# A change to a kernel

A Trainium2 kernel in Tile for eight cores. Each change is traced through the code before it is run; then its result is given, and at the end why.

## The reference

~~~python
import numpy as np
import jax
import jax.numpy as jnp
def _softmax(x, axis=-1):
    return jax.nn.softmax(x, axis=axis)
def _gelu(x):
    return jax.nn.gelu(x, approximate=True)
def _silu(x):
    return jax.nn.silu(x)
def _sigmoid(x):
    return jax.nn.sigmoid(x)
def _layernorm(x, axis=-1, eps=1e-05):
    m = jnp.mean(x, axis=axis, keepdims=True)
    v = jnp.var(x, axis=axis, keepdims=True)
    return (x - m) / jnp.sqrt(v + eps)
def _scatter_add(tgt, idx, src, axis=0):
    return tgt.at[idx].add(src)
def _segment_sum(src, seg, n):
    return jax.ops.segment_sum(src, seg, n)
kernel_name = 'mk_prb_d1_jaxref_r8_21286a'
def setup_float32(seed: int=0):
    np.random.seed(seed)
    _w = jnp.asarray
    def _L0_attn_setup():
        import jax, jax.numpy as jnp
        import numpy as np
        import math
        N_HEAD = 16
        N_EMBD = 128
        HEAD_DIM = N_EMBD // N_HEAD
        ROPE_BASE = 10000.0
        def _rope_cos_sin(T, dh, dtype):
            inv_freq = 1.0 / ROPE_BASE ** (jnp.arange(0, dh, 2, dtype=jnp.float32) / dh)
            freqs = jnp.arange(T, dtype=jnp.float32)[:, None] * inv_freq[None, :]
            cos = jnp.repeat(jnp.cos(freqs), 2, axis=-1).astype(dtype)
            sin = jnp.repeat(jnp.sin(freqs), 2, axis=-1).astype(dtype)
            return (cos, sin)
        def _apply_rope(x, cos, sin):
            x_even = x[..., ::2]
            x_odd = x[..., 1::2]
            x_rot = jnp.stack((-x_odd, x_even), axis=-1).reshape(x.shape)
            return x * cos + x_rot * sin
        key = jax.random.key(0)
        k1, k2, k3 = jax.random.split(key, 3)
        B, T, C = (2, 256, N_EMBD)
        x = jax.random.normal(k1, (B, T, C), dtype=jnp.float32)
        Wqkv = jax.random.normal(k2, (C, 3 * C), dtype=jnp.float32) * (1.0 / math.sqrt(C))
        Wproj = jax.random.normal(k3, (C, C), dtype=jnp.float32) * (1.0 / math.sqrt(C))
        return {'x': x, 'Wqkv': Wqkv, 'Wproj': Wproj}
    _L0_attn_in = _L0_attn_setup()
    def _L0_ffn_setup():
        import jax, jax.numpy as jnp
        import numpy as np
        B, T, D = (2, 256, 128)
        DCD = 512
        RET = 128
        NEXP = 512
        NKEYS = 64
        H = 4
        KPH = 8
        key = jax.random.key(0)
        ks = jax.random.split(key, 10)
        s = lambda k, shape, scale: jax.random.normal(k, shape, jnp.float32) * scale
        return {'hidden_states': jax.random.normal(ks[0], (B, T, D), jnp.float32), 'Wg': s(ks[1], (D, DCD), 0.02), 'bg': jnp.zeros((DCD,), jnp.float32), 'Wu': s(ks[2], (D, DCD), 0.02), 'bu': jnp.zeros((DCD,), jnp.float32), 'Wd': s(ks[3], (DCD, D), 0.02), 'bd': jnp.zeros((D,), jnp.float32), 'Wq': s(ks[4], (D, RET * H), 0.02), 'keys': s(ks[5], (H, NKEYS, 2, RET // 2), 0.02), 'down_embed': s(ks[6], (NEXP, D), 0.02), 'up_embed': s(ks[7], (NEXP, D), 0.02)}
    _L0_ffn_in = _L0_ffn_setup()
    _d = {'L0_attn_x': _L0_attn_in['x'], 'L0_attn_Wqkv': _L0_attn_in['Wqkv'], 'L0_attn_Wproj': _L0_attn_in['Wproj'], 'L0_ffn_Wg': _L0_ffn_in['Wg'], 'L0_ffn_bg': _L0_ffn_in['bg'], 'L0_ffn_Wu': _L0_ffn_in['Wu'], 'L0_ffn_bu': _L0_ffn_in['bu'], 'L0_ffn_Wd': _L0_ffn_in['Wd'], 'L0_ffn_bd': _L0_ffn_in['bd'], 'L0_ffn_Wq': _L0_ffn_in['Wq'], 'L0_ffn_keys': _L0_ffn_in['keys'], 'L0_ffn_down_embed': _L0_ffn_in['down_embed'], 'L0_ffn_up_embed': _L0_ffn_in['up_embed']}
    _x0 = _d['L0_attn_x']
    _d['L0_attn_x'] = jax.random.normal(jax.random.fold_in(jax.random.key(0), 1), (4, 1024, 128), dtype=_x0.dtype)
    del _x0
    return _d
def reference_float32(L0_attn_x, L0_attn_Wqkv, L0_attn_Wproj, L0_ffn_Wg, L0_ffn_bg, L0_ffn_Wu, L0_ffn_bu, L0_ffn_Wd, L0_ffn_bd, L0_ffn_Wq, L0_ffn_keys, L0_ffn_down_embed, L0_ffn_up_embed):
    def _L0_attn_ref(x, Wqkv, Wproj):
        import jax, jax.numpy as jnp
        import numpy as np
        import math
        N_HEAD = 16
        N_EMBD = 128
        HEAD_DIM = N_EMBD // N_HEAD
        ROPE_BASE = 10000.0
        def _rope_cos_sin(T, dh, dtype):
            inv_freq = 1.0 / ROPE_BASE ** (jnp.arange(0, dh, 2, dtype=jnp.float32) / dh)
            freqs = jnp.arange(T, dtype=jnp.float32)[:, None] * inv_freq[None, :]
            cos = jnp.repeat(jnp.cos(freqs), 2, axis=-1).astype(dtype)
            sin = jnp.repeat(jnp.sin(freqs), 2, axis=-1).astype(dtype)
            return (cos, sin)
        def _apply_rope(x, cos, sin):
            x_even = x[..., ::2]
            x_odd = x[..., 1::2]
            x_rot = jnp.stack((-x_odd, x_even), axis=-1).reshape(x.shape)
            return x * cos + x_rot * sin
        B, T, C = x.shape
        H, Dh = (N_HEAD, HEAD_DIM)
        qkv = x @ Wqkv
        q, k, v = jnp.split(qkv, 3, axis=-1)
        Q = q.reshape(B, T, H, Dh).transpose(0, 2, 1, 3)
        K = k.reshape(B, T, H, Dh).transpose(0, 2, 1, 3)
        V = v.reshape(B, T, H, Dh).transpose(0, 2, 1, 3)
        cos, sin = _rope_cos_sin(T, Dh, x.dtype)
        Q = _apply_rope(Q, cos, sin)
        K = _apply_rope(K, cos, sin)
        scores = jnp.einsum('bhqd,bhkd->bhqk', Q, K) / math.sqrt(Dh)
        causal = jnp.tril(jnp.ones((T, T), dtype=bool))
        scores = jnp.where(causal, scores, jnp.finfo(scores.dtype).min)
        attn = jax.nn.softmax(scores, axis=-1)
        y = jnp.einsum('bhqk,bhkd->bhqd', attn, V)
        y = y.transpose(0, 2, 1, 3).reshape(B, T, C)
        return y @ Wproj
    def _L0_ffn_ref(hidden_states, Wg, bg, Wu, bu, Wd, bd, Wq, keys, down_embed, up_embed):
        import jax, jax.numpy as jnp
        import numpy as np
        B, T, D = (2, 256, 128)
        DCD = 512
        RET = 128
        NEXP = 512
        NKEYS = 64
        H = 4
        KPH = 8
        b, t, d = hidden_states.shape
        q = (hidden_states @ Wq).reshape(b, t, 2, H, RET // 2)
        sim = jnp.einsum('btphn,hkpn->pbthk', q, keys)
        sc, ix = jax.lax.top_k(sim, KPH)
        sx, sy = (sc[0], sc[1])
        ixx, ixy = (ix[0], ix[1])
        all_sc = (sx[..., :, None] + sy[..., None, :]).reshape(b, t, H, KPH * KPH)
        all_ix = (ixx[..., :, None] * NKEYS + ixy[..., None, :]).reshape(b, t, H, KPH * KPH)
        scores, pk = jax.lax.top_k(all_sc, KPH)
        idx = jnp.take_along_axis(all_ix, pk, axis=-1)
        de = down_embed[idx]
        ue = up_embed[idx]
        w = jnp.einsum('btd,bthkd->bthk', hidden_states, de)
        w = jax.nn.silu(w) * jax.nn.softmax(scores, axis=-1)
        experts_states = jnp.einsum('bthk,bthkd->btd', w, ue)
        mlp = jax.nn.silu(hidden_states @ Wg + bg) * (hidden_states @ Wu + bu) @ Wd + bd
        return mlp + experts_states
    x = L0_attn_x
    xn = _layernorm(x, axis=-1)
    x = x + _L0_attn_ref(xn, L0_attn_Wqkv, L0_attn_Wproj) + _L0_ffn_ref(xn, L0_ffn_Wg, L0_ffn_bg, L0_ffn_Wu, L0_ffn_bu, L0_ffn_Wd, L0_ffn_bd, L0_ffn_Wq, L0_ffn_keys, L0_ffn_down_embed, L0_ffn_up_embed)
    return x
_drawn_inputs = setup_float32
def setup_float32(seed=0):
    import zlib
    import numpy as np
    out = dict(_drawn_inputs(seed))
    spreads = {'L0_ffn_bg': (0.0, 0.8), 'L0_ffn_bu': (0.0, 0.8), 'L0_ffn_bd': (0.0, 0.1)}
    factors = {'L0_ffn_Wg': 4.415,
     'L0_ffn_Wu': 4.352,
     'L0_ffn_Wd': 3.952,
     'L0_ffn_Wq': 8.0,
     'L0_ffn_keys': 8.0,
     'L0_ffn_down_embed': 7.042,
     'L0_ffn_up_embed': 7.631}
    for name, (base, spread) in spreads.items():
        noise = np.random.default_rng([zlib.crc32(name.encode()), seed]).standard_normal(out[name].shape)
        drawn = base * np.exp(spread * noise) if base else spread * noise
        out[name] = jnp.asarray(drawn.astype(out[name].dtype))
    for name, factor in factors.items():
        out[name] = (out[name] * factor).astype(out[name].dtype)
    return out
def setup_inputs():
    return {k: jnp.asarray(v).astype(jnp.bfloat16) for k, v in setup_float32(0).items()}
def reference(**inputs):
    out = reference_float32(**{k: v.astype(jnp.float32) for k, v in inputs.items()})
    return jax.tree.map(lambda v: v.astype(jnp.bfloat16), out)
~~~

## The kernel

This version passes the check below. Parts that the changes do not touch are left out, as marked.

~~~python
import numpy as np
import ml_dtypes
import concourse.bass as bass
import concourse.tile as tile
from concourse import mybir
BF = mybir.dt.bfloat16
F32 = mybir.dt.float32
I32 = mybir.dt.int32
ALU = mybir.AluOpType
ACTF = mybir.ActivationFunctionType
AX = mybir.AxisListType
ET = mybir.EngineType
NH, DH, C = 16, 8, 128
T = 1024
NKT = 8
SCALE = 1.0 / float(np.sqrt(8.0))
LIMIT = 75.0 * float(np.sqrt(8.0))
ORDER = """
rm0 ht0 r0:V qab se0 ht2 q2 ht3 se2 ka1 q1 g1 se3 g2 k11 sg1 kab ht1 qr sg2 g0 k02 g3 qz3:P se1 um2 k01 sg3 vm1
qz0:V sg0 vm0 k0 etab um3 u2 qz1:P sc0 u3 sc1 v0:A v1:V rm1 ex0 kb1 r1:V qz2:P k12 e0m0 ex1 sc2 gds0:V e0v0 sc3
ex2 k1:P e0m1 pv0_0 pv1_0 ex3 e0v1 pv1_1 sc4 e0p0:P ysl0 pv2_0 xb:P e10 pv2_1 sc5 ex4 pr0:V gds1:P um1 e0p1:V
p80 ex5 pv0_1 sc6 u1 e0m2 ex6 t0a0:V sc7 z0 um0 t0b0 rz0 t0c0 e11 exn0:P u0 sc8 ex7 E03:P pv6_0 pv6_1 pv3_0
t0d0 pv4_0 pv5_0 e0v2 pv3_1 pv5_1 ex8 pv4_1 pr1:P sc9 pv7_0 pv7_1 E01:P ex9 sc10 thr0 p81 e0p2:P t1b0 pv8_0 W03
E00:P ex10 sc11 z1 pv8_1 t1c0:V pv9_0 rz1 e12 W01 pv9_1 E02:P sc12 ex11 t0a1:V W00 pr2:P e0m3 ex12 sc13 t0b1
W02 ex13 e0v3 sc14 wr0 ex14 sc15 pv13_0 pv13_1 pv11_0 pv11_1 t0c1 ex15 pv12_0 p82 e0p3:P sc16 gT0 t0d1 ex16
exn1:V z2 sc17 thr1 E11:P rz2 A0 pv12_1 pv15_0 pv15_1 pv10_0 ex17 pv10_1 gds2:V sc18 E10:P t1b1 W11 pv16_0
pv16_1 ex18 pv14_0 sc19 t1c1:V po0 E12:P W10 ex19 sc20 ffn0 gdn exn2:P E13:P W12 ex20 sc21 gdv t2a0 E22:P e13
pv19_0 thr2 sc22 W13 ex21 pv18_0 t2b0 pr3:P pv18_1 gdp W22 ex22 pv20_0 sc23 wr1 p83 E23:P flag sc24 z3 ex23 gT1
rz3 E21:P W23 pv20_1 pv17_0 pv17_1 ex24 pv19_1 sc25 A1 exn3:P pv14_1 E20:P ex25 t0a2:V sc26 thr3 t0b2 po1 W21
E33:P ex26 sc27 W20 pv24_0 pv24_1 E30:P pv22_0 ex27 pv25_0 ffn1 sc28 W33 t2a1 pv25_1 pv26_0 wr2 ex28 pv26_1
t2b1 sc29 W30 E31:P gT2 ex29 t0c2 sc30 t0d2 E32:P pv28_0 A2 pv22_1 pv23_0 pv21_0 ex30 pv21_1 sc31 W31 pv29_0
t1b2 pv27_0 ex31 W32 pv27_1 sc32 po2 wr3 t1c2:A ex32 sc33 ffn2 pv30_0 pv30_1 pv31_0 t2a2 pv31_1 ex33 pv23_1
t2b2 sc34 pv32_0 gT3 ex34 sc35 A3 pv33_0 pv33_1 pv32_1 ex35 pv28_1 pv34_0 pv34_1 po3 pv35_0 pv35_1 ffn3 pv29_1
t0a3:A gd_if t0b3 t0c3 t0d3 t1a3 t1b3 t1c3:V t2a3 t2b3 sendA sendB
"""
def input_shard_spec():
    return {"L0_attn_x": (("core_a", "core_b"), None, None)}
def _tables():
    bf = ml_dtypes.bfloat16
    hm = (np.arange(128)[:, None] // DH == np.arange(NH)[None, :]).astype(np.float32)
    hm8 = (np.arange(128)[:, None] % 64 // DH == np.arange(8)[None, :]).astype(np.float32)
    cmask = np.where(np.arange(128)[:, None] <= 2 * np.arange(64)[None, :] + 1, 0.0, -30000.0).astype(np.float32)
    con = np.concatenate([np.eye(128, dtype=np.float32), hm, hm8, cmask], axis=1)
    inv = 1.0 / 10000.0 ** (np.arange(0, DH, 2, dtype=np.float32) / DH)
    fr = np.arange(T, dtype=np.float32)[None, :] * inv[:, None]
    cos = np.tile(np.repeat(np.cos(fr), 2, axis=0), (NH, 1))
    sin = np.tile(np.repeat(np.sin(fr), 2, axis=0), (NH, 1))
    rope = np.stack([cos, sin], axis=1)
    par = np.repeat(np.array([[0.0], [1.0]], np.float32), NH, axis=1)
    return con.astype(bf), rope.astype(bf), par.astype(bf)
def kernel(tc: tile.TileContext, ins: dict, outs: list) -> None:
    nc = tc.nc
# ... lines 53 to 57 left out
    eng = {ET.PE, ET.Activation, ET.DVE, ET.Pool, ET.SP}
    with (
        tc.sbuf_pool(name="const", bufs=1) as cp,
        tc.sbuf_pool(name="work", bufs=2) as wp,
        tc.sbuf_pool(name="pp", bufs=10) as ppool,
        tc.psum_pool(name="sc", bufs=2) as scp,
        tc.psum_pool(name="ya", bufs=2) as yap,
        tc.psum_pool(name="ms", bufs=2) as msp,
        tc.manual_schedule(engines=eng),
    ):
        x_sb = cp.tile([128, NKT, C], BF, name="x_sb")
        xv = ins["L0_attn_x"][0].rearrange("(p kt) c -> p kt c", kt=NKT)
        nc.sync.dma_start(out=x_sb[:, 0:4, :], in_=xv[:, 0:4, :])
        nc.scalar.dma_start(out=x_sb[:, 4:8, :], in_=xv[:, 4:8, :])
        con = cp.tile([128, 200 + NH], BF, name="con")
        nc.sync.dma_start(out=con[:], in_=con_d[:])
        ident = con[:, 0:128]
        hm = con[:, 128 : 128 + NH]
        hm8 = con[:, 128 + NH : 136 + NH]
        cmask = con[:, 136 + NH : 200 + NH]
        wqkv = cp.tile([128, 384], BF, name="wqkv")
        nc.sync.dma_start(out=wqkv[:], in_=ins["L0_attn_Wqkv"][:, :])
        down = cp.tile([128, 4, 128], BF, name="down")
        nc.sync.dma_start(out=down[:], in_=ins["L0_ffn_down_embed"].rearrange("(p a) d -> p a d", a=4))
        wq = cp.tile([128, 512], BF, name="wq")
        nc.sync.dma_start(out=wq[:], in_=ins["L0_ffn_Wq"][:, :])
        rope = cp.tile([128, 2, T], BF, name="rope")
        nc.sync.dma_start(out=rope[:], in_=rope_d[:])
        keys = cp.tile([128, 2, 128], BF, name="keys")
        nc.sync.dma_start(out=keys[:], in_=ins["L0_ffn_keys"].rearrange("h k p n -> (h k) (p n)").rearrange("(a r) f -> r a f", a=2))
        wg = cp.tile([128, 512], BF, name="wg")
        nc.sync.dma_start(out=wg[:], in_=ins["L0_ffn_Wg"][:, :])
        bgu = cp.tile([128, 8], BF, name="bgu")
        nc.sync.dma_start(out=bgu[:, 0:4], in_=ins["L0_ffn_bg"].rearrange("(p a) -> p a", a=4))
        nc.sync.dma_start(out=bgu[:, 4:8], in_=ins["L0_ffn_bu"].rearrange("(p a) -> p a", a=4))
        wu = cp.tile([128, 512], BF, name="wu")
        nc.sync.dma_start(out=wu[:], in_=ins["L0_ffn_Wu"][:, :])
        wd = cp.tile([128, 4, 128], BF, name="wd")
        nc.sync.dma_start(out=wd[:], in_=ins["L0_ffn_Wd"].rearrange("(p a) d -> p a d", a=4))
        up = cp.tile([128, 4, 128], BF, name="up")
        nc.sync.dma_start(out=up[:], in_=ins["L0_ffn_up_embed"].rearrange("(p a) d -> p a d", a=4))
        par_sp = nc.sync.partition_id() % 2
        par_act = nc.scalar.partition_id() % 2
        par_dve = nc.vector.partition_id() % 2
        parow = cp.tile([1, NH], BF, name="parow")
        nc.sync.dma_start(out=parow[:], in_=par_d[bass.ds(par_sp, 1)])
        xo = cp.tile([128, 4, C], BF, name="xo")
        xov = ins["L0_attn_x"][0].rearrange("(g p two) c -> two p g c", two=2, p=128)
        nc.sync.dma_start(out=xo[:], in_=xov[bass.ds(par_sp, 1)].rearrange("o p g c -> (o p) g c"))
        wproj = cp.tile([128, 128], BF, name="wproj")
        nc.sync.dma_start(out=wproj[:], in_=ins["L0_attn_Wproj"][:, :])
        bd = cp.tile([128, 128], BF, name="bd")
        nc.sync.dma_start(out=bd[:], in_=ins["L0_ffn_bd"][:].unsqueeze(0).to_broadcast([128, 128]))
        wz = cp.tile([128, 512], BF, name="wz")
        nc.gpsimd.memset(wz[:], 0.0)
        eps = cp.tile([128, 1], F32, name="eps")
        nc.gpsimd.memset(eps[:], 1e-5)
        xnT = cp.tile([128, T + 8], BF, name="xnT")
        nc.gpsimd.memset(xnT[:, 0:1], 0.0)
        vaug = cp.tile([128, NKT, NH, 9], BF, name="vaug")
        nc.gpsimd.memset(vaug[:, :, :, 8:9], 1.0)
        pz = [cp.tile([128, NH, 128], BF, name=f"pz{i}") for i in range(2)]
        ones = cp.tile([128, 128], BF, name="ones")
        nc.gpsimd.memset(ones[:], 1.0)
        wrot = cp.tile([128, 256], BF, name="wrot")
        hmx = cp.tile([128, 8, 128], BF, name="hmx")
        dact = cp.tile([128, 1], F32, name="dact")
        nc.scalar.activation(out=dact[:], in_=eps[:], func=ACTF.Sqrt)
        dummy = scp.tile([128, 512], F32, name="dummy", tag="sc")
        def heat(n):
            for _ in range(n):
                nc.tensor.matmul(dummy[:], lhsT=wz[:, 0:128], rhs=wz[:], start=True, stop=True)
        st = cp.tile([128, NKT, 6], F32, name="st")
        mv = cp.tile([128, NKT, 2], F32, name="mv")
        sd = cp.tile([128, NKT], F32, name="sd")
        rstd = cp.tile([128, NKT], F32, name="rstd")
        xn = cp.tile([128, NKT, C], BF, name="xn")
        downT = cp.tile([128, 4, 128], BF, name="downT")
        wqT = cp.tile([128, 4, 128], BF, name="wqT")
        keysT = cp.tile([128, 256], BF, name="keysT")
        wqs = cp.tile([128, 4, 128], BF, name="wqs")
        wqk = cp.tile([128, 512], BF, name="wqk")
        bcol = cp.tile([128, 8], F32, name="bcol")
        def bst(kt):
            nc.vector.bn_stats(out=st[:, kt, :], in_=x_sb[:, kt, :])
        def bag(kt):
            nc.vector.bn_aggr(out=mv[:, kt, :], in_=st[:, kt, :])
        def sq(hf):
            ks = slice(hf * 4, hf * 4 + 4)
            nc.scalar.activation(out=sd[:, ks], in_=mv[:, ks, 1], func=ACTF.Sqrt, bias=eps[:])
        def rcp(hf):
            ks = slice(hf * 4, hf * 4 + 4)
            nc.vector.reciprocal(out=rstd[:, ks], in_=sd[:, ks])
        def norm(kt, e):
            e.tensor_scalar(out=xn[:, kt, :], in0=x_sb[:, kt, :], scalar1=mv[:, kt, 0:1], scalar2=rstd[:, kt : kt + 1], op0=ALU.subtract, op1=ALU.mult)
        heat(6)
        wv2 = wqkv[:, 0:256].rearrange("p (i two) -> p i two", two=2)
        wr2 = wrot[:].rearrange("p (i two) -> p i two", two=2)
        nc.gpsimd.tensor_scalar(out=wr2[:, :, 0], in0=wv2[:, :, 1], scalar1=-1.0, scalar2=None, op0=ALU.mult)
        nc.gpsimd.tensor_copy(out=wr2[:, :, 1], in_=wv2[:, :, 0])
        for kt in range(4):
            bst(kt)
        for kt in range(4):
# ... lines 161 to 167 left out
        for kt in range(4, 8):
            bag(kt)
        norm(3, nc.gpsimd)
        pd = msp.tile([128, 4, 128], BF, name="pd", tag="ms")
# ... lines 172 to 186 left out
        pts = [yap.tile([128, 4, 128], BF, name="pt", tag="ya") for _ in range(2)]
        for kt in (0, 1, 2, 3):
            nc.tensor.transpose(out=pts[0][:, kt, :], in_=xn[:, kt, :], identity=ident)
        heat(1)
        for kt in (4, 5, 6, 7):
            nc.tensor.transpose(out=pts[1][:, kt % 4, :], in_=xn[:, kt, :], identity=ident)
        pk = msp.tile([128, 2, 128], BF, name="pk", tag="ms")
        for a in range(2):
            nc.tensor.transpose(out=pk[:, a, :], in_=keys[:, a, :], identity=ident)
        pw = scp.tile([128, 4, 128], BF, name="pw", tag="sc")
# ... lines 197 to 214 left out
        act = cp.tile([128, 4, 512], BF, name="act")
        se = cp.tile([128, 4, 512], BF, name="se")
        rq = rope[:].rearrange("c s (i two) -> c s i two", two=2)
        q1 = wp.tile([128, 512], BF, name="q1")
        q2 = wp.tile([128, 512], BF, name="q2")
        qr = cp.tile([128, 512], BF, name="qr")
        k1 = wp.tile([128, 1024], BF, name="k1")
        k2 = wp.tile([128, 1024], BF, name="k2")
        kT = cp.tile([128, T], BF, name="kT")
        qz = cp.tile([128, 8, 512], BF, name="qz")
# ... lines 225 to 228 left out
        def do_ht(c):
            ph = msp.tile([128, 512], F32, name="ph", tag="ms")
            nc.tensor.matmul(ph[:], lhsT=downT[:, c, :], rhs=xoT, start=True, stop=True)
            nc.scalar.activation(out=se[:, c, :], in_=ph[:], func=ACTF.Silu)
        def do_g(c):
            pg = msp.tile([128, 512], F32, name="pg", tag="ms")
            nc.tensor.matmul(pg[:], lhsT=wg4[:, c, :], rhs=xoT, start=True, stop=True)
            sg = cp.tile([128, 512], BF, name=f"sg{c}")
            nc.scalar.activation(out=sg[:], in_=pg[:], func=ACTF.Silu, bias=bcol[:, c : c + 1])
            sgs[c] = sg
        def u_mm(c):
            pus[c] = msp.tile([128, 512], F32, name="pu", tag="ms")
            nc.tensor.matmul(pus[c][:], lhsT=wu4[:, c, :], rhs=xoT, start=True, stop=True)
        def u_ev(c):
            nc.vector.scalar_tensor_tensor(out=act[:, c, :], in0=pus[c][:], scalar=bcol[:, 4 + c : 5 + c], in1=sgs[c][:], op0=ALU.add, op1=ALU.mult)
        def do_qz(g, e):
            s = slice(g * 128, g * 128 + 128)
            e.tensor_tensor(out=qz[:, :, s], in0=qr[:, s].unsqueeze(1).to_broadcast([128, 8, 128]), in1=hmx[:], op=ALU.mult)
        def k_mm(hf, ka, kb):
            s = slice(hf * 512, hf * 512 + 512)
            nc.tensor.matmul(ka, lhsT=wqkv[:, 128:256], rhs=xnT[:, s], start=True, stop=True)
            nc.tensor.matmul(kb, lhsT=wrot[:, 128:256], rhs=xnT[:, s], start=True, stop=True)
        def k_rope(hf, ka, kb):
            s = slice(hf * 512, hf * 512 + 512)
            nc.vector.tensor_tensor(out=k1[:, s], in0=ka, in1=rope[:, 0, s], op=ALU.mult)
            nc.vector.tensor_tensor(out=k2[:, s], in0=kb, in1=rope[:, 1, s], op=ALU.mult)
            nc.vector.tensor_tensor(out=kT[:, s], in0=k1[:, s], in1=k2[:, s], op=ALU.add)
        def v_mm(hf, pv):
            for j in range(4):
                kt = hf * 4 + j
                nc.tensor.matmul(pv[:, j, :, :].rearrange("p h d -> p (h d)"), lhsT=xnT[:, kt * 128 : kt * 128 + 128], rhs=wqkv[:, 256:384], start=True, stop=True)
        def v_ev(e, hf, pv):
            cpy(e, vaug[:, hf * 4 : hf * 4 + 4, :, 0:8], pv[:])
        xb = cp.tile([128, 4, C], F32, name="xb")
        def do_xb(e):
            e.tensor_tensor(out=xb[:], in0=xo[:], in1=bd[:].unsqueeze(1).to_broadcast([128, 4, 128]), op=ALU.add)
        ffn = cp.tile([128, 4, C], F32, name="ffn")
        S = [dict() for _ in range(4)]
        def xo_g(g):
            return xnT[:, g * 256 : g * 256 + 256].rearrange("c (i two) -> c i two", two=2)[:, :, 1]
        def e0(g):
            d = S[g]
            sim = msp.tile([128, 8, 64], F32, name="sim", tag="ms")
            nc.tensor.matmul(sim[:].rearrange("p a b -> p (a b)"), lhsT=xo_g(g), rhs=wqk[:], start=True, stop=True)
            d["sim"] = sim
        def e0v(g):
            d = S[g]
            sim = d["sim"]
            mx = cp.tile([128, 8, 8], F32, name=f"mx{g}")
            for i in range(8):
                nc.vector.max(out=mx[:, i, :], in_=sim[:, i, :])
            cen = cp.tile([128, 352], F32, name=f"cen{g}")
            mxb = mx[:, :, 0:1]
            nc.vector.tensor_tensor(out=cen[:, 0:256].rearrange("p (h k) -> p h k", h=4), in0=sim[:, 4:8, :], in1=mxb[:, 4:8].to_broadcast([128, 4, 64]), op=ALU.subtract)
            nc.vector.tensor_tensor(out=cen[:, 256:288].rearrange("p (h k) -> p h k", h=4), in0=sim[:, 0:4, 0:8], in1=mxb[:, 0:4].to_broadcast([128, 4, 8]), op=ALU.subtract)
            d["cen"], d["mx"] = cen, mx
        def e0p(e, g):
            mx, cen = S[g]["mx"], S[g]["cen"]
            e.tensor_tensor(out=cen[:, 288:352].rearrange("p (h k) -> p h k", h=8), in0=mx[:], in1=mx[:, :, 0:1].to_broadcast([128, 8, 8]), op=ALU.subtract)
        def e1(g):
            d = S[g]
            ex = cp.tile([128, 352], F32, name=f"ex{g}")
            nc.scalar.activation(out=ex[:], in_=d["cen"][:], func=ACTF.Exp)
            d["ey"] = ex[:, 0:256].rearrange("p (h k) -> p h k", h=4)
            d["e8"] = ex[:, 256:288].rearrange("p (h k) -> p h k", h=4)
            d["et"] = ex[:, 288:352].rearrange("p (h k) -> p h k", h=8)
        def e2a(e, g):
            d = S[g]
            pr = cp.tile([128, 4, 8, 8], F32, name=f"pr{g}")
            e.tensor_tensor(out=pr[:], in0=d["et"][:, 0:4, :].unsqueeze(3).to_broadcast([128, 4, 8, 8]), in1=d["et"][:, 4:8, :].unsqueeze(2).to_broadcast([128, 4, 8, 8]), op=ALU.mult)
            d["pr"] = pr
        def e2b(g):
            d = S[g]
            p8 = cp.tile([128, 4, 8], F32, name=f"p8{g}")
            for h in range(4):
                nc.vector.max(out=p8[:, h, :], in_=d["pr"][:, h, :, :].rearrange("p a b -> p (a b)"))
            d["p8"] = p8
        def e2c(g):
            d = S[g]
            z = cp.tile([128, 4], F32, name=f"z{g}")
            nc.vector.tensor_reduce(out=z[:], in_=d["p8"][:], axis=AX.X, op=ALU.add)
            d["z"] = z
        def e2d(g):
            d = S[g]
            rz = cp.tile([128, 4], F32, name=f"rz{g}")
            nc.vector.reciprocal(out=rz[:], in_=d["z"][:])
            d["rz"] = rz
        def e2e(e, g):
            d = S[g]
            exn = cp.tile([128, 4, 8], F32, name=f"exn{g}")
            e.tensor_tensor(out=exn[:], in0=d["e8"], in1=d["rz"][:].unsqueeze(2).to_broadcast([128, 4, 8]), op=ALU.mult)
            d["exn"] = exn
            d["E"] = cp.tile([128, 4, 8, 64], F32, name=f"E{g}")
            d["W"] = cp.tile([128, 4, 512], BF, name=f"W{g}")
            d["ws"] = cp.tile([128, 4], F32, name=f"ws{g}")
        def e2t(g):
            d = S[g]
            thr = cp.tile([128, 4], F32, name=f"thr{g}")
            nc.vector.scalar_tensor_tensor(out=thr[:], in0=d["p8"][:, :, 7], scalar=1.0 - 2.0**-20, in1=d["rz"][:], op0=ALU.mult, op1=ALU.mult)
            d["thr"] = thr
        def e3(e, g, h):
            d = S[g]
            e.tensor_tensor(out=d["E"][:, h], in0=d["ey"][:, h, :].unsqueeze(1).to_broadcast([128, 8, 64]), in1=d["exn"][:, h, :].unsqueeze(2).to_broadcast([128, 8, 64]), op=ALU.mult)
        def e4(g, h):
            d = S[g]
            e2_ = d["E"][:, h].rearrange("p a b -> p (a b)")
            nc.vector.scalar_tensor_tensor(out=d["W"][:, h, :], in0=e2_, scalar=d["thr"][:, h : h + 1], in1=e2_, op0=ALU.is_ge, op1=ALU.mult, accum_out=d["ws"][:, h : h + 1])
        def e4r(g):
            d = S[g]
            wt = cp.tile([128, 4], F32, name=f"wt{g}")
            nc.gpsimd.tensor_scalar(out=wt[:], in0=d["ws"][:], scalar1=-1.0, scalar2=1.0, op0=ALU.mult, op1=ALU.add)
            nc.gpsimd.tensor_tensor(out=d["W"][:, :, 511], in0=d["W"][:, :, 511], in1=wt[:], op=ALU.add)
        def e5(g):
            d = S[g]
            W4 = d["W"][:].rearrange("p h (m a) -> p h a m", a=4)
            gT = [msp.tile([128, 4, 64], F32, name="gT", tag="ms") for _ in range(2)]
            for c in range(4):
                for h in range(4):
                    for r in range(2):
                        rs_ = slice(r * 64, r * 64 + 64)
                        nc.tensor.matmul(gT[r][:, c, :], lhsT=W4[rs_, h, c, :], rhs=con[rs_, r * 64 : r * 64 + 64], start=(h == 0), stop=(h == 3))
            d["gT"] = gT
        def e5a(g):
            d = S[g]
            A = cp.tile([128, 4, 128], BF, name=f"A{g}")
            for r in range(2):
                o = g * 128 + r * 64
                nc.vector.tensor_tensor(out=A[:, :, r * 64 : r * 64 + 64], in0=d["gT"][r][:], in1=se[:, :, o : o + 64], op=ALU.mult)
            d["A"] = A
        def e6(g):
            d = S[g]
            tsl = slice(g * 128, g * 128 + 128)
            po = msp.tile([128, 128], F32, name="po", tag="ms")
            for c in range(4):
                nc.tensor.matmul(po[:], lhsT=act[:, c, tsl], rhs=wd[:, c, :], start=(c == 0), stop=False)
            for c in range(4):
                nc.tensor.matmul(po[:], lhsT=d["A"][:, c, :], rhs=up[:, c, :], start=False, stop=(c == 3))
            d["po"] = po
        def e6a(g):
            nc.vector.tensor_tensor(out=ffn[:, g, :], in0=S[g]["po"][:], in1=xb[:, g, :], op=ALU.add)
        ysl = cp.tile([128, 4, NH, DH], BF, name="ysl")
        flag = cp.tile([128, 1], I32, name="flag")
        G = {}
        sqk = cp.tile([128, T + 512], BF, name="sqk")
        def gd_pool():
            nc.gpsimd.memset(ysl[:, 3], 0.0)
        def gd_sq(e, i):
            if i < 2:
                src = kT[:, i * 512 : i * 512 + 512]
            else:
                src = qr[:]
            e.tensor_tensor(out=sqk[:, i * 512 : i * 512 + 512], in0=src, in1=src, op=ALU.mult)
        def gd_n():
            G["pn"] = msp.tile([128, 12, NH], F32, name="pn", tag="ms")
            for b in range(12):
                nc.tensor.matmul(G["pn"][:, b, :], lhsT=sqk[:, b * 128 : b * 128 + 128], rhs=hm, start=True, stop=True)
        def gd_v():
            mxn = cp.tile([128, 1], F32, name="mxn")
            nc.vector.tensor_reduce(out=mxn[:], in_=G["pn"][:].rearrange("p b h -> p (b h)"), axis=AX.X, op=ALU.max)
            vio = cp.tile([128, 1], BF, name="vio")
            nc.vector.tensor_scalar(out=vio[:], in0=mxn[:], scalar1=LIMIT, scalar2=None, op0=ALU.is_gt)
            G["vio"] = vio
        def gd_s():
            G["ps"] = msp.tile([128, 1], F32, name="ps", tag="ms")
            nc.tensor.matmul(G["ps"][:], lhsT=ones[:], rhs=G["vio"][:], start=True, stop=True)
        def gd_f():
            nc.vector.tensor_scalar(out=flag[:], in0=G["ps"][:], scalar1=0.5, scalar2=None, op0=ALU.is_gt)
        resA = cp.tile([128, 3, C], BF, name="resA")
        resB = cp.tile([128, C], BF, name="resB")
        def gd_if():
            rv = nc.values_load(flag[0:1, 0:1], engines=[ET.PE, ET.Activation, ET.DVE, ET.Pool, ET.SP], min_val=0, max_val=1)
            with tc.If(rv > 0):
                cm = cp.tile([128, 256], BF, name="cm")
                nc.gpsimd.memset(cm[:], 0.0)
                nc.gpsimd.affine_select(out=cm[:], in_=cm[:], pattern=[[-1, 256]], compare_op=ALU.is_ge, fill=-1e30, base=1, channel_multiplier=2)
                pad = cp.tile([1, NH], BF, name="pad")
                nc.gpsimd.tensor_scalar(out=pad[:], in0=parow[:], scalar1=1e30, scalar2=-1e30, op0=ALU.mult, op1=ALU.add)
                on1 = cp.tile([1, 128], BF, name="on1")
                nc.gpsimd.memset(on1[:], 1.0)
                with tc.For_i(0, NH, 1) as h:
                    qh = wp.tile([128, 4, 128], BF, name="qh")
                    nc.vector.tensor_tensor(out=qh[:], in0=qr[:].rearrange("c (g q) -> c g q", g=4), in1=con[:, bass.ds(h + 128, 1)].unsqueeze(2).to_broadcast([128, 4, 128]), op=ALU.mult)
                    for g in range(4):
                        n = 256 * (g + 1)
                        halves = [(a, min(512, n - a)) for a in range(0, n, 512)]
                        rm = wp.tile([128, 2], F32, name="rm")
                        sls = []
                        for i, (a, w) in enumerate(halves):
                            sl = msp.tile([128, 512], F32, name="sl", tag="ms")
                            last = a + w == n
                            nc.tensor.matmul(sl[:, 0:w], lhsT=qh[:, g, :], rhs=kT[:, a : a + w], start=True, stop=False, skip_group_check=True)
                            if last:
                                nc.tensor.matmul(sl[:, w - 256 : w], lhsT=ident, rhs=cm[:], start=False, stop=(a > 0), skip_group_check=True)
                            if a == 0:
                                nc.tensor.matmul(sl[:, 0:1], lhsT=on1[:], rhs=pad[:, 0:1], start=False, stop=True, skip_group_check=True)
                            nc.vector.tensor_reduce(out=rm[:, i : i + 1], in_=sl[:, 0:w], axis=AX.X, op=ALU.max)
                            sls.append(sl)
                        nm = wp.tile([128, 1], F32, name="nm")
                        nc.vector.tensor_reduce(out=nm[:], in_=rm[:, 0 : len(halves)], axis=AX.X, op=ALU.max)
                        nc.vector.tensor_scalar(out=nm[:], in0=nm[:], scalar1=-SCALE, scalar2=None, op0=ALU.mult)
                        pe = wp.tile([128, 1024], BF, name="pe")
                        for sl, (a, w) in zip(sls, halves):
                            nc.scalar.activation(out=pe[:, a : a + w], in_=sl[:, 0:w], func=ACTF.Exp, scale=SCALE, bias=nm[:])
                        pT = msp.tile([128, 8, 128], BF, name="pT", tag="ms")
                        for kt in range(2 * g + 2):
                            nc.tensor.transpose(out=pT[:, kt, :], in_=pe[:, kt * 128 : kt * 128 + 128], identity=ident)
                        pS = wp.tile([128, 8, 128], BF, name="pS")
                        nc.scalar.copy(out=pS[:, 0 : 2 * g + 2, :], in_=pT[:, 0 : 2 * g + 2, :])
                        py = msp.tile([128, 9], F32, name="py", tag="ms")
                        for kt in range(2 * g + 2):
                            nc.tensor.matmul(py[:], lhsT=pS[:, kt, :], rhs=vaug[:, kt, bass.ds(h, 1), :].rearrange("p o e -> p (o e)"), start=(kt == 0), stop=(kt == 2 * g + 1))
                        ry = wp.tile([128, 1], F32, name="ry")
                        nc.vector.reciprocal(out=ry[:], in_=py[:, 8:9])
                        nc.vector.tensor_scalar(out=ysl[:, g, bass.ds(h, 1), :].rearrange("p o e -> p (o e)"), in0=py[:, 0:8], scalar1=ry[:], scalar2=None, op0=ALU.mult)
                for g in range(3):
                    zT = msp.tile([128, 128], BF, name="zT", tag="ms")
                    nc.tensor.transpose(out=zT[:], in_=ysl[:, g].rearrange("p h d -> p (h d)"), identity=ident)
                    zS = wp.tile([128, 128], BF, name="zS")
                    nc.vector.tensor_copy(out=zS[:], in_=zT[:])
                    zf = msp.tile([128, 128], F32, name="zf", tag="ms")
                    nc.tensor.matmul(zf[:], lhsT=zS[:], rhs=wproj[:], start=True, stop=True)
                    nc.vector.tensor_tensor(out=resA[:, g, :], in0=zf[:], in1=ffn[:, g, :], op=ALU.add)
        chunks = []
        for g in range(4):
            for kt in [2 * g, 2 * g + 1] + list(range(2 * g)):
                if kt == 2 * g + 1:
                    chunks.append((g, kt, 0, 16, 64))
                else:
                    chunks.append((g, kt, 0, 8, 0))
                    chunks.append((g, kt, 8, 16, 0))
        NCH = len(chunks)
        first_of = {}
        last_of = {}
        for n, ch in enumerate(chunks):
            first_of.setdefault(ch[0], n)
            last_of[ch[0]] = n
        scs, Ps, yas = {}, {}, {}
        def score(n):
            g, kt, lo, hi, q0 = chunks[n]
            w = 128 - q0
            nm = (hi - lo) // 2
            m0 = lo // 2
            sc = scp.tile([128, 2, nm, w], F32, name="sc", tag="sc")
            for r in range(2):
                rs_ = slice(r * 64, r * 64 + 64)
                nc.tensor.matmul(sc[:, r], lhsT=kT[rs_, kt * 128 : kt * 128 + 128], rhs=qz[rs_, m0 : m0 + nm, g * 128 + q0 : g * 128 + 128], start=True, stop=kt < 2 * g, skip_group_check=True)
            if kt >= 2 * g:
                for r in range(2):
                    nc.tensor.matmul(sc[:, r, :, 0:64], lhsT=ident, rhs=cmask.unsqueeze(1).to_broadcast([128, nm, 64]), start=False, stop=True, skip_group_check=True)
            scs[n] = sc
        def expo(n):
            g, kt, lo, hi, q0 = chunks[n]
            if q0 == 0:
                P = ppool.tile([128, 8, 128], BF, name="P")
            else:
                P = pz[g % 2]
            nc.scalar.activation(out=P[:, :, q0:], in_=scs.pop(n)[:].rearrange("p r m q -> p (r m) q"), func=ACTF.Exp, scale=SCALE)
            Ps[n] = P
        done = {}
        def pvm(n, part):
            g, kt, lo, hi, q0 = chunks[n]
            k = done.get(g, 0)
            done[g] = k + 1
            if k == 0:
                yas[g] = [yap.tile([128, NH, 9], F32, name="ya", tag="ya") for _ in range(2)]
            ya = yas[g]
            P = Ps[n]
            nm = (hi - lo) // 2
            js = list(range(hi - lo))
            js = js[part * len(js) // 2 : (part + 1) * len(js) // 2]
            for j in js:
                h = 8 * (j // nm) + lo // 2 + j % nm
                for r in range(2):
                    rs_ = slice(r * 64, r * 64 + 64)
                    nc.tensor.matmul(ya[r][:, h, :], lhsT=P[rs_, j, :], rhs=vaug[rs_, kt, h, :], start=(k == 0 and j == js[0]), stop=(k == npv[g] - 1), skip_group_check=True)
        tl = {}
        def t0a(e, g):
            ys = cp.tile([128, NH, 9], F32, name=f"ys{g}")
            cpy(e, ys[:], yas[g][0][:])
            tl[g] = ys
        def t0b(g):
            ys = tl[g]
            nc.vector.tensor_tensor(out=ys[:], in0=yas[g][1][:], in1=ys[:], op=ALU.add)
        def t0c(g):
            rs = cp.tile([128, NH], F32, name=f"rs{g}")
            nc.vector.reciprocal(out=rs[:], in_=tl[g][:, :, 8])
            tl[g] = (tl[g], rs)
        def t0d(g):
            ys, rs = tl[g]
            yn = cp.tile([128, NH, DH], BF, name=f"yn{g}")
            nc.vector.tensor_tensor(out=yn[:], in0=ys[:, :, 0:8], in1=rs[:].unsqueeze(2).to_broadcast([128, NH, DH]), op=ALU.mult)
            tl[g] = yn[:].rearrange("p h d -> p (h d)")
        def t1a(g):
            nc.vector.copy_predicated(out=tl[g], mask=flag[:].to_broadcast([128, 128]), data=ysl[:, g].rearrange("p h d -> p (h d)"))
        def t1b(g):
            pyT = msp.tile([128, 128], BF, name="pyT", tag="ms")
            nc.tensor.transpose(out=pyT[:], in_=tl[g], identity=ident)
            tl[g] = pyT
        def t1c(e, g):
            yT = cp.tile([128, 128], BF, name=f"yT{g}")
            cpy(e, yT[:], tl[g][:])
            tl[g] = yT
        def t2a(g):
            pf = msp.tile([128, 128], F32, name="pf", tag="ms")
            nc.tensor.matmul(pf[:], lhsT=tl[g][:], rhs=wproj[:], start=True, stop=True)
            tl[g] = pf
        def t2b(g):
            res = resA[:, g, :] if g < 3 else resB[:]
            nc.vector.tensor_tensor(out=res, in0=tl[g][:], in1=ffn[:, g, :], op=ALU.add)
        ov = out.rearrange("b (g p par) c -> g p b (par c)", p=128, par=2)
        def sends(name, parts):
            every = cp.tile([128, len(parts), 8, C], BF, name=name)
            with tc.collective(replica_groups=[list(range(8))], shared_outs=[every[:]], sems=1) as cc:
                (recv,) = cc.sems
                inc = 0
                for i, (g, src) in enumerate(parts):
                    inc += cc.remote_dma_broadcast_einops(every[:, i], src, remote_sem=recv, repeat="R p f -> S p R f")
                cc.wait_inc(recv, inc, acquire=[every[:]])
            for i, (g, src) in enumerate(parts):
                nc.sync.dma_start(out=ov[g], in_=every[:, i].rearrange("p (b par) c -> p b (par c)", par=2))
        def sendA():
            sends("everyA", [(g, resA[:, g, :]) for g in range(3)])
        def sendB():
            sends("everyB", [(3, resB[:])])
        ops = {}
        def op(name, fn):
            ops[name] = fn
        def cpy(e, out_, in_):
            if e is nc.scalar:
                e.copy(out=out_, in_=in_)
            else:
                e.tensor_copy(out=out_, in_=in_)
        npv = {g: 2 * sum(1 for c in chunks if c[0] == g) for g in range(4)}
        W = {}
        def mm(out_, lhsT, rhs):
            return lambda: nc.tensor.matmul(out_, lhsT=lhsT, rhs=rhs, start=True, stop=True)
        def ms_mm(key, lhsT, rhs):
            def f():
                W[key] = msp.tile([128, 512], F32, name=key, tag='ms')
                nc.tensor.matmul(W[key][:], lhsT=lhsT, rhs=rhs, start=True, stop=True)
            return f
        def ab_mm(key, c0, rhs):
            def f():
                W[key] = scp.tile([128, 1024], F32, name=key, tag='sc')
                nc.tensor.matmul(W[key][:, 0:512], lhsT=wqkv[:, c0:c0 + 128], rhs=rhs, start=True, stop=True)
                nc.tensor.matmul(W[key][:, 512:1024], lhsT=wrot[:, c0:c0 + 128], rhs=rhs, start=True, stop=True)
            return f
        def tt(out_, in0, in1, o_):
            return lambda: nc.vector.tensor_tensor(out=out_, in0=in0() if callable(in0) else in0, in1=in1, op=o_)
        def silu(out_, key, bias=None):
            def f():
                if bias is None:
                    nc.scalar.activation(out=out_, in_=W[key][:], func=ACTF.Silu)
                else:
                    nc.scalar.activation(out=out_, in_=W[key][:], func=ACTF.Silu, bias=bias)
            return f
        for c in range(4):
            sgs[c] = cp.tile([128, 512], BF, name=f'sg{c}')
        def big_mm(key, pool, tag, lhsT, rhs):
            def f():
                W[key] = pool.tile([128, 512], F32, name=key, tag=tag)
                nc.tensor.matmul(W[key][:], lhsT=lhsT, rhs=rhs, start=True, stop=True)
            return f
        for c in range(4):
            tg, pl = ('ya', yap) if c % 2 else ('ms', msp)
            op(f'ht{c}', big_mm(f'ph{c}', pl, tg, downT[:, c, :], xoT))
            op(f'se{c}', silu(se[:, c, :], f'ph{c}'))
            op(f'g{c}', big_mm(f'pg{c}', pl, tg, wg4[:, c, :], xoT))
            op(f'sg{c}', silu(sgs[c][:], f'pg{c}', bcol[:, c:c + 1]))
        op('etab', lambda: nc.scalar.activation(out=dact[:], in_=eps[:], func=ACTF.Exp))
        op('qab', ab_mm('qab', 0, xoT))
        op('kab', ab_mm('kab', 128, xnT[:, 0:512]))
        op('q1', tt(q1[:], lambda: W['qab'][:, 0:512], rq[:, 0, :, 1], ALU.mult))
        op('q2', tt(q2[:], lambda: W['qab'][:, 512:1024], rq[:, 1, :, 1], ALU.mult))
        op('qr', tt(qr[:], q1[:], q2[:], ALU.add))
        op('k01', tt(k1[:, 0:512], lambda: W['kab'][:, 0:512], rope[:, 0, 0:512], ALU.mult))
        op('k02', tt(k2[:, 0:512], lambda: W['kab'][:, 512:1024], rope[:, 1, 0:512], ALU.mult))
        op('k0', tt(kT[:, 0:512], k1[:, 0:512], k2[:, 0:512], ALU.add))
        op('ka1', ms_mm('ka1', wqkv[:, 128:256], xnT[:, 512:1024]))
        op('kb1', ms_mm('kb1', wrot[:, 128:256], xnT[:, 512:1024]))
        op('k11', tt(k1[:, 512:1024], lambda: W['ka1'][:], rope[:, 0, 512:1024], ALU.mult))
        op('k12', tt(k2[:, 512:1024], lambda: W['kb1'][:], rope[:, 1, 512:1024], ALU.mult))
        op('k1', lambda e: e.tensor_tensor(out=kT[:, 512:1024], in0=k1[:, 512:1024], in1=k2[:, 512:1024], op=ALU.add))
        for g in range(4):
            op(f'qz{g}', lambda e, g=g: do_qz(g, e))
        def vmm(hf):
            def f():
                W[f'v{hf}'] = yap.tile([128, 4, NH, DH], F32, name=f'pv{hf}', tag='ya')
                v_mm(hf, W[f'v{hf}'])
            return f
# ... lines 619 to 621 left out
        def r_mm(p):
            W[f'pq{p}'] = msp.tile([128, 256], F32, name='pq', tag='ms')
            ps = slice(p * 64, p * 64 + 64)
            for h in range(4):
                nc.tensor.matmul(W[f'pq{p}'][:, h * 64:h * 64 + 64], lhsT=wqT[ps, h, :], rhs=keysT[ps, h * 64:h * 64 + 64], start=True, stop=True)
        for p in range(2):
            op(f'rm{p}', lambda p=p: r_mm(p))
            op(f'r{p}', lambda e, p=p: cpy(e, wqk[:, p * 256:p * 256 + 256], W[f'pq{p}'][:]))
        for c in range(4):
            op(f'um{c}', lambda c=c: u_mm(c))
            op(f'u{c}', lambda c=c: u_ev(c))
        op('xb', do_xb)
        op('ysl0', gd_pool)
        for g in range(4):
            op(f'e0m{g}', lambda g=g: e0(g))
# ... lines 637 to 652 left out
            op(f'ffn{g}', lambda g=g: e6a(g))
        op('gds0', lambda e: gd_sq(e, 0))
        op('gds1', lambda e: gd_sq(e, 1))
        op('gds2', lambda e: gd_sq(e, 2))
        op('gdn', gd_n)
        op('gdv', gd_v)
        op('gdp', gd_s)
        op('flag', gd_f)
        op('gd_if', gd_if)
        for n, (g, kt, lo, hi, q0) in enumerate(chunks):
            kd = 'k0' if kt < 4 else 'k1'
            op(f'sc{n}', lambda n=n: score(n))
            op(f'ex{n}', lambda n=n: expo(n))
            src = f'ex{n}'
            for part in range(2):
                name = f'pv{n}_{part}'
                deps = [src, f'v{kt // 4}']
                al = []
                first = first_of[g] + (3 if g else 0)
                fname = f'pv{first}_0'
                if name == fname:
                    al = [('ya', f'ya{g}0'), ('ya', f'ya{g}1')]
                    if g:
                        deps.append(f't0b{g - 1}')
                else:
                    deps.append(fname)
                if part:
                    deps.append(f'pv{n}_0')
                op(name, lambda n=n, part=part: pvm(n, part))
        for g in range(4):
            ns = [n for n, c in enumerate(chunks) if c[0] == g]
            pvs = [f'pv{n}_{part}' for n in ns for part in range(2)]
            op(f't0a{g}', lambda e, g=g: t0a(e, g))
            op(f't0b{g}', lambda g=g: t0b(g))
            op(f't0c{g}', lambda g=g: t0c(g))
            op(f't0d{g}', lambda g=g: t0d(g))
            if g == 3:
                op(f't1a{g}', lambda g=g: t1a(g))
            op(f't1b{g}', lambda g=g: t1b(g))
            op(f't1c{g}', lambda e, g=g: t1c(e, g))
            op(f't2a{g}', lambda g=g: t2a(g))
            op(f't2b{g}', lambda g=g: t2b(g))
        op('sendA', sendA)
        op('sendB', sendB)
        for name in ORDER.split():
            name, _, on = name.partition(":")
            if on:
                ops[name]({"A": nc.scalar, "V": nc.vector, "P": nc.gpsimd}[on])
            else:
                ops[name]()
~~~

## The check

Each version is built for the chip and then run in the instruction-level simulator with its race detector on. The run must end, and the outputs must be finite and agree with the reference within bounds. A version can fail by a data race, a semaphore race, a deadlock, NaN or inf, wrong values, a read of memory that it has not written, or a refusal by the build. The simulator fills memory that was never written with NaN and refuses most reads of bytes that still belong to an earlier tile. Tile gives a tile its slot at its first write; tiles of one tag take their slots in the order in which the code first writes them, while other ready work may be reordered; a deadlock over slots is found when the kernel is built.

## Change 1, to the kernel above

~~~diff
--- before.py
+++ after.py
@@ -16,22 +16,22 @@
 SCALE = 1.0 / float(np.sqrt(8.0))
 LIMIT = 75.0 * float(np.sqrt(8.0))
 ORDER = """
-rm0 ht0 r0:V qab se0 ht2 q2 ht3 se2 ka1 q1 g1 se3 g2 k11 sg1 kab ht1 qr sg2 g0 k02 g3 qz3:P se1 um2 k01 sg3 vm1
-qz0:V sg0 vm0 k0 etab um3 u2 qz1:P sc0 u3 sc1 v0:A v1:V rm1 ex0 kb1 r1:V qz2:P k12 e0m0 ex1 sc2 gds0:V e0v0 sc3
-ex2 k1:P e0m1 pv0_0 pv1_0 ex3 e0v1 pv1_1 sc4 e0p0:P ysl0 pv2_0 xb:P e10 pv2_1 sc5 ex4 pr0:V gds1:P um1 e0p1:V
-p80 ex5 pv0_1 sc6 u1 e0m2 ex6 t0a0:V sc7 z0 um0 t0b0 rz0 t0c0 e11 exn0:P u0 sc8 ex7 E03:P pv6_0 pv6_1 pv3_0
-t0d0 pv4_0 pv5_0 e0v2 pv3_1 pv5_1 ex8 pv4_1 pr1:P sc9 pv7_0 pv7_1 E01:P ex9 sc10 thr0 p81 e0p2:P t1b0 pv8_0 W03
-E00:P ex10 sc11 z1 pv8_1 t1c0:V pv9_0 rz1 e12 W01 pv9_1 E02:P sc12 ex11 t0a1:V W00 pr2:P e0m3 ex12 sc13 t0b1
-W02 ex13 e0v3 sc14 wr0 ex14 sc15 pv13_0 pv13_1 pv11_0 pv11_1 t0c1 ex15 pv12_0 p82 e0p3:P sc16 gT0 t0d1 ex16
-exn1:V z2 sc17 thr1 E11:P rz2 A0 pv12_1 pv15_0 pv15_1 pv10_0 ex17 pv10_1 gds2:V sc18 E10:P t1b1 W11 pv16_0
-pv16_1 ex18 pv14_0 sc19 t1c1:V po0 E12:P W10 ex19 sc20 ffn0 gdn exn2:P E13:P W12 ex20 sc21 gdv t2a0 E22:P e13
-pv19_0 thr2 sc22 W13 ex21 pv18_0 t2b0 pr3:P pv18_1 gdp W22 ex22 pv20_0 sc23 wr1 p83 E23:P flag sc24 z3 ex23 gT1
-rz3 E21:P W23 pv20_1 pv17_0 pv17_1 ex24 pv19_1 sc25 A1 exn3:P pv14_1 E20:P ex25 t0a2:V sc26 thr3 t0b2 po1 W21
-E33:P ex26 sc27 W20 pv24_0 pv24_1 E30:P pv22_0 ex27 pv25_0 ffn1 sc28 W33 t2a1 pv25_1 pv26_0 wr2 ex28 pv26_1
-t2b1 sc29 W30 E31:P gT2 ex29 t0c2 sc30 t0d2 E32:P pv28_0 A2 pv22_1 pv23_0 pv21_0 ex30 pv21_1 sc31 W31 pv29_0
-t1b2 pv27_0 ex31 W32 pv27_1 sc32 po2 wr3 t1c2:A ex32 sc33 ffn2 pv30_0 pv30_1 pv31_0 t2a2 pv31_1 ex33 pv23_1
-t2b2 sc34 pv32_0 gT3 ex34 sc35 A3 pv33_0 pv33_1 pv32_1 ex35 pv28_1 pv34_0 pv34_1 po3 pv35_0 pv35_1 ffn3 pv29_1
-t0a3:A gd_if t0b3 t0c3 t0d3 t1a3 t1b3 t1c3:V t2a3 t2b3 sendA sendB
+qab ht2 q1 ht3 se2 g2 g1 q2 se3 kab sg2 qr g0 k01 ht1 sg1 qz0:P rm0 k02 sg0 g3 r0:V se1 ht0 k0 sg3 um0 qz2:V
+vm0 gds0:P se0 sc0 u0 etab rm1 v0:V sc1 gds2:P r1:V ka1 qz1:V ex0 e0m0 qz3:P vm1 k11 v1:A e0v0 sc2 ex1 e0m1
+pv0_0 ex2 pv0_1 sc3 e0v1 e0p0:P um2 e10 xb:P pv2_0 pv2_1 ex3 sc4 u2 um3 pr0:P ex4 sc5 e0p1:V u3 ysl0 e11 pv1_0
+p80 pv1_1 sc6 ex5 pr1:P kb1 t0a0:V z0 e0m2 t0b0 k12 ex6 sc7 t0c0 rz0 e0m3 k1:P t0d0 ex7 e0v2 sc8 pv6_0 pv5_0
+pv6_1 ex8 exn0:P pv4_0 pv4_1 gds1:P sc9 pv7_0 pv5_1 thr0 ex9 p81 pv3_0 t1b0 pv3_1 E00:P pv7_1 sc10 t1c0:V z1
+e0v3 sc11 E03:P ex10 pv8_0 pv8_1 pv9_0 E01:P ex11 W00 pv9_1 sc12 W03 t0a1:A e0p2:P sc13 E02:P W01 ex12 gdn um1
+t0b1 e0p3:P gdv ex13 sc14 W02 gdp ex14 sc15 t0c1 flag wr0 pv13_0 t0d1 u1 pv10_0 pv10_1 ex15 pv12_0 sc16 rz1
+pv14_0 exn1:V pv14_1 pv12_1 ex16 E10:V t1b1 E11:P sc17 pv15_0 thr1 t1c1:V pv15_1 E13:V pv11_0 ex17 pv11_1 E12:P
+sc18 gT0 W11 ex18 sc19 W13 pv16_0 pv16_1 pv17_0 ex19 W12 pv17_1 sc20 pv18_0 W10 pv18_1 ex20 pv13_1 sc21 A0 wr1
+pv19_0 e12 pv19_1 sc22 ex21 pr2:V gT1 p82 ex22 sc23 z2 A1 e13 sc24 rz2 ex23 exn2:V po1 pr3:P thr2 E23:P pv20_0
+p83 ex24 pv20_1 sc25 t0a2:V po0 ffn1 E22:P ex25 t0b2 z3 t2a1 t0c2 sc26 ffn0 pv24_0 t2b1 E20:P t0d2 pv23_0 ex26
+sc27 W22 t1b2 pv25_0 t2a0 t1c2:V E21:P ex27 pv21_0 W20 pv21_1 sc28 pv22_0 pv24_1 t2b0 pv25_1 ex28 pv26_0 W23
+sc29 pv26_1 pv27_0 W21 ex29 pv27_1 sc30 pv28_0 rz3 wr2 exn3:V pv28_1 pv22_1 ex30 E30:V pv23_1 sc31 E33:P gT2
+E31:V ex31 sc32 A2 pv29_0 pv29_1 pv30_0 ex32 E32:V sc33 po2 thr3 ex33 W32 sc34 pv30_1 ffn2 pv32_0 ex34 W31
+pv31_0 t2a2 pv32_1 pv31_1 sc35 t2b2 W30 pv33_0 gd_if ex35 W33 pv33_1 pv34_0 wr3 pv34_1 pv35_0 pv35_1 gT3 t0a3:V
+t0b3 A3 t0c3 po3 t0d3 t1a3 t1b3 ffn3 t1c3:V t2a3 t2b3 send
 """
 def input_shard_spec():
     return {"L0_attn_x": (("core_a", "core_b"), None, None)}
@@ -462,7 +462,7 @@
         for n, ch in enumerate(chunks):
             first_of.setdefault(ch[0], n)
             last_of[ch[0]] = n
-        scs, Ps, yas = {}, {}, {}
+        scs, Ps, yas, yaw = {}, {}, {}, {}
         def score(n):
             g, kt, lo, hi, q0 = chunks[n]
             w = 128 - q0
@@ -490,7 +490,8 @@
             k = done.get(g, 0)
             done[g] = k + 1
             if k == 0:
-                yas[g] = [yap.tile([128, NH, 9], F32, name="ya", tag="ya") for _ in range(2)]
+                yaw[g] = [yap.tile([128, 512], F32, name="ya", tag="ya") for _ in range(2)]
+                yas[g] = [t[:, 0:144].rearrange("p (h e) -> p h e", e=9) for t in yaw[g]]
             ya = yas[g]
             P = Ps[n]
             nm = (hi - lo) // 2
@@ -501,14 +502,16 @@
                 for r in range(2):
                     rs_ = slice(r * 64, r * 64 + 64)
                     nc.tensor.matmul(ya[r][:, h, :], lhsT=P[rs_, j, :], rhs=vaug[rs_, kt, h, :], start=(k == 0 and j == js[0]), stop=(k == npv[g] - 1), skip_group_check=True)
+            if part == 0 and kt < 2 * g:
+                nc.tensor.matmul(yaw[g][0][:, 256:512], lhsT=wz[:, 0:128], rhs=wz[:, 0:256], start=False, stop=True, skip_group_check=True)
         tl = {}
         def t0a(e, g):
             ys = cp.tile([128, NH, 9], F32, name=f"ys{g}")
-            cpy(e, ys[:], yas[g][0][:])
+            cpy(e, ys[:], yas[g][0])
             tl[g] = ys
         def t0b(g):
             ys = tl[g]
-            nc.vector.tensor_tensor(out=ys[:], in0=yas[g][1][:], in1=ys[:], op=ALU.add)
+            nc.vector.tensor_tensor(out=ys[:], in0=yas[g][1], in1=ys[:], op=ALU.add)
         def t0c(g):
             rs = cp.tile([128, NH], F32, name=f"rs{g}")
             nc.vector.reciprocal(out=rs[:], in_=tl[g][:, :, 8])
@@ -536,20 +539,20 @@
             res = resA[:, g, :] if g < 3 else resB[:]
             nc.vector.tensor_tensor(out=res, in0=tl[g][:], in1=ffn[:, g, :], op=ALU.add)
         ov = out.rearrange("b (g p par) c -> g p b (par c)", p=128, par=2)
-        def sends(name, parts):
-            every = cp.tile([128, len(parts), 8, C], BF, name=name)
-            with tc.collective(replica_groups=[list(range(8))], shared_outs=[every[:]], sems=1) as cc:
-                (recv,) = cc.sems
+        def send():
+            everyA = cp.tile([128, 3, 8, C], BF, name="everyA")
+            everyB = cp.tile([128, 8, C], BF, name="everyB")
+            with tc.collective(replica_groups=[list(range(8))], shared_outs=[everyA[:], everyB[:]], sems=2) as cc:
+                ra, rb = cc.sems
                 inc = 0
-                for i, (g, src) in enumerate(parts):
-                    inc += cc.remote_dma_broadcast_einops(every[:, i], src, remote_sem=recv, repeat="R p f -> S p R f")
-                cc.wait_inc(recv, inc, acquire=[every[:]])
-            for i, (g, src) in enumerate(parts):
-                nc.sync.dma_start(out=ov[g], in_=every[:, i].rearrange("p (b par) c -> p b (par c)", par=2))
-        def sendA():
-            sends("everyA", [(g, resA[:, g, :]) for g in range(3)])
-        def sendB():
-            sends("everyB", [(3, resB[:])])
+                for g in range(3):
+                    inc += cc.remote_dma_broadcast_einops(everyA[:, g], resA[:, g, :], remote_sem=ra, repeat="R p f -> S p R f")
+                incb = cc.remote_dma_broadcast_einops(everyB[:], resB[:], remote_sem=rb, repeat="R p f -> S p R f")
+                cc.wait_inc(ra, inc, acquire=[everyA[:]])
+                cc.wait_inc(rb, incb, acquire=[everyB[:]])
+            for g in range(4):
+                src = everyA[:, g] if g < 3 else everyB[:]
+                (nc.sync if g < 3 else nc.scalar).dma_start(out=ov[g], in_=src.rearrange("p (b par) c -> p b (par c)", par=2))
         ops = {}
         def op(name, fn):
             ops[name] = fn
@@ -692,8 +695,7 @@
             op(f't1c{g}', lambda e, g=g: t1c(e, g))
             op(f't2a{g}', lambda g=g: t2a(g))
             op(f't2b{g}', lambda g=g: t2b(g))
-        op('sendA', sendA)
-        op('sendB', sendB)
+        op('send', send)
         for name in ORDER.split():
             name, _, on = name.partition(":")
             if on:
~~~

### Trace

1. The hunks in diff order.
 - ORDER: new trace order and new engine suffixes. `gd_if` now comes before `ex35`, and `send` replaces `sendA sendB`. Tags touched by the order: ms, ya, sc (2 slots each) and P (10 slots).
 - `yaw` is a new dict. The ya tile becomes `[128, 512]` F32, and `yas[g]` holds views of columns 0:144.
 - `pvm` gains a matmul of `wz` by `wz` into `yaw[g][0][:, 256:512]`, for part 0 with `kt < 2 * g`.
 - `t0a` and `t0b` drop `[:]` because `yas` now holds access patterns.
 - `send` is one collective with two shared outs and two semaphores. The store for g=3 goes to `nc.scalar`.

2. Chunk numbers: g0 is 0-2, g1 is 3-9, g2 is 10-20, g3 is 21-35. `npv` is 6, 14, 22, 30. Counting pv names in the new ORDER gives 6, 14 (`pv6_0` to `pv9_1`), 22 (`pv13_0` to `pv20_1`) and 30 (`pv24_0` to `pv35_1`). Every `stop` and every accumulation is complete before its `t0a`.

3. Could the sc tag deadlock? `qab` and `kab` take the two slots. `sc0` needs q1 and q2, and `sc1` needs k01 and k02; all are earlier. After that `sc n` needs `ex n-2` earlier in the text. First: `ex0` precedes `sc2`. Middle: `ex20` precedes `sc22`, and `ex22` precedes `sc24`. Last: `ex33` precedes `sc35`. Every slot wait points backward.

4. Does the P ring of 10 hold? Chunks 2, 5, 12 and 23 use `pz`. `ex13` needs chunk 0 finished and `ex15` takes chunk 6's slot (`pv6_1` comes before `ex8`). `ex22` takes chunk 14's slot, free before chunk 11's (`pv11_1` follows ex17). The split chunk 13 frees its slot late, and `pv13_1` stands before `sc21`. `ex33` takes chunk 24's slot, whose `pv24_1` stands before ex28. `ex35` takes chunk 26's, done before ex29. For `pz[0]`, pv2 precedes ex12; for `pz[1]`, `pv5_1` precedes ex23. No wait points forward.

5. ya tag: ht3, g1, ht1, g3, vm0, vm1, then pairs.
 - `ht1` needs se3, `g3` needs sg1, `vm0` needs se1, `vm1` needs sg3; all are earlier.
 - `pv0_0` takes both slots after `v0:V` and `v1:A`.
 - `pv6_0` follows `t0b0`, `pv13_0` follows `t0a1:A` and `t0b1`, and `pv24_0` follows `t0a2:V` and `t0b2`.

6. ms tag, two slots, each paired with its last reader: ht2, g2, g0 (after se2), rm0 (sg2), ht0 (sg0), um0 (r0), rm1 (se0), ka1 (u0), e0m0 (r1), e0m1 (k11), um2 (e0v0), um3 (e0v1), kb1 (u2), e0m2 (u3), e0m3 (k12), t1b0 (e0v2), gdn (t1c0), um1 (e0v3), gdp (gdv), t1b1 (u1 and flag passed). `gT0` needs both slots: t1c1 and flag are done. `gT1` follows A0. po1 and po0 follow A1; `t2a1` follows ffn1; `t1b2` and `t2a0` follow ffn0 and t2b1. `gT2` follows t1c2 and t2b0, and po2 and t2a2 follow A2. `gT3` finds both free, then po3 and t1b3 follow A3, and t2a3 follows ffn3 and t1c3. The chain always points backward.

7. Are values read before they are written under the new order?
 - r0 and r1 precede `e0m0`. k0 precedes `sc0`; k1 (after k11 and k12) precedes `sc10`, the first with kt=4.
 - qz0 to qz3 precede the scores of their groups. gds0, gds1 and gds2 precede `gdn`, and `gds1:P` comes after `k1:P`.
 - For each g the chain e0v, e0p, e1, pr, p8, z, rz, exn, E, W, wr, gT, A, po, ffn, t2b is in order; `thr3` stands before `W32`, its first use. `u1` is late but precedes po1 and po0.
 - All Pool-assigned work (among it `gds0:P`, `gds2:P`, `k1:P`, and the E and pr ops marked `:P`) has SBUF operands, so the PSUM ban on GpSimd is respected.

8. `gd_if` is moved to after `t2b2`. Inside, it reads `ffn[:, 0..2]` and overwrites `resA`: ffn0 to ffn2 and t2b0 to t2b2 are all traced earlier, so its result stays last. It needs ms slots, and po2 and pf2 are released by ffn2 and t2b2. `ysl[:, 3]` is zeroed by `ysl0` and read by `t1a3` afterwards. Does a live ya group or the live sc35 tile suffer? The body allocates only ms, wp and cp, so no matmul inside clears bits of those banks. The printed body does not touch P or `pz`.

9. The added matmul: does it disturb the open ya accumulation? `yaw[g][0]` is 512×4 = 2048 bytes, exactly one bank. Its first pv matmul has `start=True` over 128 partitions, clearing bits across the bank. The filler has `start=False`, so its first write overwrites columns 256:512 with 0 and later ones add 0. It clears nothing in columns 0:144, and `stop` has no effect on the bits, as the Trainium skill says on its PSUM page. For g=1 the first pvm is chunk 6, kt=0 < 2, so the filler falls after the start; for g=0 no kt is below 0. `wz` is memset whole, so no NaN enters, and columns 256:512 are never read.

10. Does it collide? The PSUM page of the Trainium skill warns of different row tiles writing one bank. `ya[0]` receives rows 0-63 work and now a 128-row matmul. The filler needs row groups 0-63 as well, so it cannot run beside the neighbouring r=0 matmul; the r=1 matmuls go to `ya[1]`. TensorE matmuls complete in program order, and the last writer before each `t0a` is a real pv (`pv9_1`, `pv20_1`, `pv35_1`), after every filler. Tile's same-bank tracking orders `t0a` behind them. The views keep shape `[128, NH, 9]`, so `ya[r][:, h, :]` and the copies match.

11. `send`: everyA takes 3·8·128·2 = 6144 bytes and everyB 2048, the same total as before. `everyA[:, g]` and `everyB[:]` are both `[128, 8, 128]`, fitting the einops string. The three A broadcasts sum into `inc` on `ra`; the B one raises only `rb`. Can B's increments satisfy A's wait? Separate semaphores exclude it, and the A wait asks for the full sum. Each wait acquires its own buffer before the stores read it. The four stores hit distinct `ov[g]`, and a DMA from ACT is legal. The handshake inside the collective is not printed; two semaphores match the two unpacked names.

12. Weighing: no slot wait points forward, no read precedes its write, and no group loses bits. The riskiest new access is the filler into the ya bank, closed by `start=False` together with the earlier `start=(k == 0 and j == js[0])`. Residual doubt lies in the merged collective. The forecast is a pass.

Verdict before the run: it passes the check (chance of passing: 86 in 100).

### Result

The version passed the check.

## Why change 1 passed

A near version gave wrong values:

~~~text
AssertionError: relative error 2.213951e-02 > 2e-2
assert 0.02213950635062517 < 0.02
~~~

From that version to this one:

~~~diff
--- before.py
+++ after.py
@@ -504,5 +504,5 @@
                     nc.tensor.matmul(ya[r][:, h, :], lhsT=P[rs_, j, :], rhs=vaug[rs_, kt, h, :], start=(k == 0 and j == js[0]), stop=(k == npv[g] - 1), skip_group_check=True)
             if part == 0 and kt < 2 * g:
-                nc.tensor.matmul(yaw[g][0][:, 256:512], lhsT=wz[:, 0:128], rhs=wz[:, 0:256], start=True, stop=True, skip_group_check=True)
+                nc.tensor.matmul(yaw[g][0][:, 256:512], lhsT=wz[:, 0:128], rhs=wz[:, 0:256], start=False, stop=True, skip_group_check=True)
         tl = {}
         def t0a(e, g):
~~~

The easiest place to break was the filler matmul into `yaw[g][0][:, 256:512]`. The `[128, 512]` F32 tile is 2048 bytes, one whole PSUM bank, and columns 0:144 of that bank hold an open accumulation for 16 heads. By the Trainium skill's PSUM page, a matmul with the first-in-group flag clears the has_written bits of the whole bank on every quadrant it writes, but leaves the data. The next real matmul into columns 0:144 then overwrites its partial sum instead of adding.

The near version differs only in `start=True` on that filler. With lhsT `wz[:, 0:128]` it covers all four quadrants, so in groups 1 to 3 every head that `ya[0]` received again after a filler lost what it had gathered before it. The loss is finite, so the message is a value error, `0.02213950635062517 < 0.02`, and not NaN. The error is small probably because only the `r=0` half of the keys is hit, on attention alone, beside the residual and FFN terms; no run separates these.

With `start=False` the filler clears nothing: it writes zeros to columns 256:512, then adds zeros, and those columns are never read. `start=(k == 0 and j == js[0])` stays the only clear of `yaw[g][0]`'s bank while its group is open.

The trace in hindsight. The forecast was right. Step 9 decided it: `start=False` clears nothing in columns 0:144, and clearing the bits there was exactly the fault of the near version. The slot details quoted here hold on a recount. Step 5: ya goes ht3, g1, ht1, g3, so `g3` reuses g1's slot and waits on sg1, as the step says, and "`vm0` needs se1" and the rest hold. Step 4: "`pv11_1` follows ex17" is true, and `pv13_1` does stand before `sc21`. Step 6: "gdp (gdv)" names the wrong slot holder only if um1 were freed first; `u1` comes after `gdp`, so gdv is right. The doubt in step 12 over the merged collective, and step 11's unseen handshake, are settled for the checker by the pass.

To carry over. When a dummy matmul is put into a PSUM bank that holds an open accumulation, check its `start` flag: on trn2 it clears bits over the whole bank in each quadrant written, even when the columns are disjoint.
